# Two decayed-attention layers with a top-8 mixture of experts between them

A Trainium2 kernel in raw Bass, and a series of changes to it. Each change is traced through the code, then its result is given.

Layer 0 works through eight batches of 256 rows: the tensor engine forms transposes, projections and scores in PSUM banks, the scalar engine copies transposes and projections out, and the vector engine masks the scores straight from their banks, normalizes rows and selects eight of 64 experts per row. The Pool scatters normalized rows into `y_rows`, 512 rows per expert, and the expert phase replaces each expert's rows by its results through two alternating buffers. Layer 1 gathers those results, combines them, and runs gated attention and a feed-forward block, with the last stages of one batch running inside the turn of the next. Each engine follows its own instruction list. Counting semaphores, waited on by value, order the engines, the DMAs and the reuse of buffers.

## The inputs

The reference program's inputs, by name, type and shape:

~~~text
L0_attn_x: float32 [8, 256, 256]
L0_attn_Wqkv: float32 [256, 768]
L0_attn_bqkv: float32 [768]
L0_attn_Wout: float32 [256, 256]
L0_attn_bout: float32 [256]
L0_attn_slopes: float32 [16]
L0_ffn_gate_w: float32 [64, 256]
L0_ffn_w_gate: float32 [64, 96, 256]
L0_ffn_w_up: float32 [64, 96, 256]
L0_ffn_w_down: float32 [64, 256, 96]
L1_attn_slope_rate: float32 [16, 1, 1]
L1_attn_w_qkv: float32 [6144, 256]
L1_attn_w_gate: float32 [2048, 256]
L1_attn_w_out: float32 [256, 2048]
L1_attn_norm_w: float32 [2048]
L1_ffn_w_gate: float32 [1024, 256]
L1_ffn_w_up: float32 [1024, 256]
L1_ffn_w_down: float32 [256, 1024]
~~~

## The kernel

This version passes the check below. Parts that the changes do not touch are left out, as marked.

~~~python
from contextlib import ExitStack
import numpy as np
import concourse.bass as bass
from concourse import mybir
F32 = mybir.dt.float32
F32R = mybir.dt.float32r
BF16 = mybir.dt.bfloat16
I32 = mybir.dt.int32
U32 = mybir.dt.uint32
ALU = mybir.AluOpType
ACT = mybir.ActivationFunctionType
AX = mybir.AxisListType.X
P = 128
NB, SEQ, D = 8, 256, 256
T = NB * SEQ
TB = SEQ // P
DC = D // P
H0, HD0 = 16, 16
G0 = 4
NG = H0 // G0
E, TOPK, FE = 64, 8, 96
CAP = 2 * T * TOPK // E
CT = CAP // P
H1, HD1 = 16, 128
C1 = H1 * HD1
FH = 1024
HJ = FH // P
EPS_LN, EPS_RMS = 1e-5, 1e-6
LOWEST = -3.0e38
VG = C1 // 512
HW, FW = DC * 3 * HD1, DC * 2 * P
OUT_SPLIT = H1 - 2
RING = 4
LAYER0_R_WORDS = 2 * DC * SEQ + 2 * DC * 3 * D
HQ = P // (2 * HD0)
ROW_FILLS = 2 * (CAP // 2) // (H1 * SEQ // D)
# ... lines 37 to 39 left out
EXPERT_WORDS = 2 * (DC * 2 * FE + D) + 4 * CT * D + 2 * CAP
EXPERT_R_WORDS = 4 * (DC * 2 * FE + D) + 4 * DC * CAP + 4 * CAP
W1_WORDS = DC * C1 * 4 + H1 * D + 3 * HJ * D
W1_PIECES = E // 2
DROPPED = 65536.0
SENDS = 4
COMBINE_FROM = E - TOPK + 3
CONSTS = {}
# ... lines 48 to 52 left out
NCONST = _at
# ... lines 54 to 66 left out
class Steps:
    def __init__(self, eng, sem, per, turn):
        self.eng, self.sem, self.per, self.base, self.n = eng, sem, per, turn * per, 0
    def done(self, ins):
        ins.then_inc(self.sem, 1)
        self.n += 1
    def settled(self, alone=None):
        self.eng.wait_ge(self.sem, self.base + self.n)
        if alone is not None:
            self.eng.sem_inc(alone, 1)
    def end(self):
        assert self.n == self.per, (self.n, self.per)
def build(nc, x, consts, ids, w0, b0qk, b0v, w0out, b0out, slopes0, gatew, moe_in, moe_down,
          slopes1, w1, norm1, identity, out,
          xhat_rows, slot_ids, y_rows):
    with ExitStack() as ctx:
        def sb(name, shape, dt=F32):
            return ctx.enter_context(nc.sbuf_tensor(name, shape, dt))
        def sem(name):
            return ctx.enter_context(nc.semaphore(name))
        bank = [ctx.enter_context(nc.psum_tensor(f"bank{i}", [P, 512], F32)) for i in range(8)]
        X = sb("X", [P, T // P, D])
# ... lines 89 to 95 left out
        SLOT = sb("SLOT", [P, NB, TB * TOPK], I32)
        WGT = sb("WGT", [P, NB, TB * TOPK])
# ... lines 98 to 103 left out
        mv = sb("mv", [P, TB, 2])
        mv2 = sb("mv2", [P, TB, 2])
        var = sb("var", [P, TB])
        var2 = sb("var2", [P, TB])
        rstd = sb("rstd", [P, TB])
        rstd2 = sb("rstd2", [P, TB])
        half = sb("half", [P, T // P])
        rows = sb("rows", [P, TB * RING, D])
        sidx = sb("sidx", [P, TB * TOPK], I32)
        wcur = sb("wcur", [P, TB * TOPK])
        def region(tensor):
            at = [0]
            def take(shape, dt=F32):
# ... lines 117 to 128 left out
        def stage(*tensors):
            with ExitStack() as own:
                takes = [region(own.enter_context(nc.sbuf_tensor(name, [P, words], dt)))
# ... lines 132 to 136 left out
        WF = take([HJ, FW + D])
# ... lines 138 to 144 left out
        PX = [take_s([DC, HQ, 2, SEQ]) for _ in range(2)]
        PJ = [take([HQ, DC, 2, P]) for _ in range(2)]
# ... lines 147 to 154 left out
        GW = take([DC, E])
# ... lines 156 to 184 left out
        WE = DC * 2 * FE
# ... lines 186 to 198 left out
        PD = [take([3, P]) for _ in range(2)]
# ... lines 200 to 205 left out
        xh4 = xh3
        NAMES = """
        x_first x_loaded ident_loaded consts_loaded small_loaded w0_loaded w0o_loaded norm_loaded nslope_ready decay0_exp
        decay1_exp decay0_ready decay1_ready bf_ready cleared_v half_ready
        a_w0hi a_w0lo a_xlo a_bqz
        a_xhat a_xT_ps a_xT a_q_ps a_k_ps a_v_ps a_q a_k a_v a_sc_ps a_prob a_pv_ps a_oT
        a_out_ps a_x1 a_xh2 a_x2T_ps a_x2T a_log_ps a_logit a_ln_steps a_var a_rstd a_ln2_steps a_var2 a_rstd2
        a_sel_steps a_ntop a_exp a_selb a_rank_ps a_pos_steps a_slot_steps a_scat zeros_ready low_rows_cleared high_rows_cleared
        b_x_ps b_xhi b_xlo b_whi b_wlo b_dhi b_dlo
        b_gu_ps b_silu b_h b_hhi b_hlo b_y_ps b_ya b_yb
        l1_loaded w1o_scaled dve_carrier pool_carrier
        d_sidx d_wcur d_comb_steps d_ln3_steps d_var3 d_rstd3 d_xh3 d_x3T_ps d_x3T d_x3lo d_x4lo d_whi d_wlo d_v_ps d_v
        d_qk_ps d_qk d_g_ps d_g d_s_ps d_p d_o_ps d_go d_sq d_ssq d_y_ps d_ssq_ps d_var d_rms d_x3
        d_ln4_steps d_var4 d_rstd4 d_xh4 d_x4T_ps d_x4T d_h_ps d_sg d_h d_hhi d_hlo d_down d_ghi d_glo d_out d_stored
        """.split()
        S = {n: sem(n) for n in NAMES}
# ... lines 222 to 231 left out
        V_USE, F_USE, H_USE, USES = 0, VG, VG + HJ, VG + HJ + H1
# ... lines 233 to 254 left out
        def after(eng, name, value):
            if not isinstance(value, int) or value > 0:
                eng.wait_ge(S[name], value)
        NSMALL = 5
        STATS = ((0, 1), (1, 2), (2, NB))
        B2 = 2
        LASTB = NB - 1
        SENT = 16 * TB * TOPK
        def all_sent(eng):
            for i in range(SENDS):
                eng.wait_ge(a_sent[i], SENT * (NB // SENDS))
        block = ctx.enter_context(nc.Block())
        @block.sync
        def _(sp):
            sp.dma_start(X[:, 0:TB, :], x[:, 0:TB, :]).then_inc(S["x_first"], 16)
            sp.dma_start(ident[:], identity).then_inc(S["ident_loaded"], 16)
            sp.dma_start(cst, consts).then_inc(S["consts_loaded"], 16)
            sp.dma_start(W0, w0).then_inc(S["w0_loaded"], 16)
            sp.dma_start(W0o, w0out).then_inc(S["w0o_loaded"], 16)
            sp.dma_start(GW, gatew).then_inc(S["w0o_loaded"], 16)
            sp.dma_start(nrm[:], norm1).then_inc(S["norm_loaded"], 16)
            sp.wait_ge(S["zeros_ready"], 1)
            n = H1 * SEQ // D
            pieces = y_rows.rearrange("(e h j n) d -> h j e (n d)", h=2, j=ROW_FILLS // 2, n=n)
            for h, done in enumerate(("low_rows_cleared", "high_rows_cleared")):
                for j in range(ROW_FILLS // 2):
                    zeros = D1[E * (j % 2):E * (j % 2 + 1)].rearrange("p a b -> p (a b)")
                    sp.dma_start(pieces[h, j], zeros).then_inc(S[done], 16)
            sp.wait_ge(S["a_pv_ps"], NB * DC)
            def load_expert(e, s):
                after(sp, "b_wlo", e - 1)
                after(sp, "b_dlo", e - 1)
                sp.dma_start(Wraw[s][:, 0:WE], moe_in[bass.ds(e, 1)].rearrange("a p n -> (a p) n")
                             ).then_inc(b_wgu[s], 16)
                sp.dma_start(Wraw[s][0:FE, WE:], moe_down[bass.ds(e, 1)].rearrange("a f d -> (a f) d")
                             ).then_inc(b_wdn[s], 16)
            def store_expert(e, s):
                sp.wait_ge(S["b_ya"], e + 1)
                sp.wait_ge(S["b_yb"], e + 1)
                sp.dma_start(y_rows[bass.ds(e * CAP, CAP), :].rearrange("(p c) d -> p c d", c=CT),
                             yo[s]).then_inc(b_stored[s], 16)
            def expert_step(e, s, more=True):
                if more:
# ... lines 298 to 303 left out
            def load_layer1(i):
                n = W1_WORDS // W1_PIECES
                sp.dma_start(W1[:, bass.ds(i * n, n)], w1[:, bass.ds(i * n, n)]).then_inc(S["l1_loaded"], 16)
            with sp.Fori(0, E // B2 - 2) as i:
                expert_step(i * 2 + 1, 1)
# ... lines 309 to 316 left out
            for s in range(2):
                sp.wait_ge(b_stored[s], 16 * E // 2)
            with sp.Fori(0, NB) as b:
                sp.wait_ge(S["d_out"], b + 1)
                sp.dma_start(out[bass.ds(b * SEQ, SEQ), :].rearrange("(t p) d -> p t d", p=P),
                             x3).then_inc(S["d_stored"], 16)
            sp.wait_ge(S["d_stored"], 16 * NB)
        def a_scatter(pool, b, pairs=range(TB * TOPK)):
            if pairs[0] == 0:
                pool.wait_ge(S["a_scat"], b + 1)
                pool.sem_inc(S["pool_carrier"], 1)
            for c in pairs:
                pool.indirect_dma_start(
                    y_rows, bass.IndirectOffsetOnAxis(ap=scat[b % SENDS][:, c:c + 1].bitcast(U32), axis=0),
                    xh2[b % SENDS][:, c // TOPK, :], None, bounds_check=E * CAP - 1, oob_is_err=False,
                ).then_inc(a_sent[b % SENDS], 16)
        def rsqrt(pool, ready, done, v, r, n):
            pool.wait_ge(S[ready], n)
            pool.tensor_tensor(r, v, half[:, 0:v.shape[-1]], ALU.pow).then_inc(S[done], 1)
        @block.gpsimd
        def _(pool):
            pool.memset(one[:], 1.0)
            pool.memset(half[:], -0.5).then_inc(S["half_ready"], 1)
            pool.memset(D1[:], 0.0).then_inc(S["zeros_ready"], 1)
            pool.wait_ge(S["half_ready"], 1)
            for i, (lo, hi) in enumerate(STATS):
                rsqrt(pool, "a_var", "a_rstd", varA[:, lo * TB:hi * TB], rstdA[:, lo * TB:hi * TB], i + 1)
            def turn(b, back, send):
                if send:
                    if b == 2:
                        pool.wait_ge(S["low_rows_cleared"], 16 * (ROW_FILLS // 2))
                    if b == 3:
                        pool.wait_ge(S["high_rows_cleared"], 16 * (ROW_FILLS // 2))
                    a_scatter(pool, b - 2, range(5))
                if back:
                    rsqrt(pool, "a_var2", "a_rstd2", var2[:], rstd2[:], b)
                if send:
                    a_scatter(pool, b - 2, range(5, TB * TOPK))
            for b in range(NB + 1):
                turn(b, b > 0, b > 1)
            a_scatter(pool, LASTB)
            pool.wait_ge(S["a_slot_steps"], NB * SLOT_STEPS)
            all_sent(pool)
            def load_rows(e, s):
# ... lines 361 to 377 left out
            def gather_rows(b, k):
                if k >= RING:
                    pool.wait_ge(S["d_comb_steps"], b * COMB_STEPS + TB * (k - RING + 1))
                    pool.sem_inc(S["pool_carrier"], 1)
                for t in range(TB):
                    gather_row(column(t, k), row_at(t, k))
            def gather_row(c, at):
                pool.indirect_dma_start(
                    rows[:, at, :], None, y_rows,
                    bass.IndirectOffsetOnAxis(ap=sidx[:, c:c + 1].bitcast(U32), axis=0),
                    bounds_check=E * CAP - 1, oob_is_err=False).then_inc(d_row[c], 16)
            slots_of(0)
            for k in range(TOPK):
                top_expert = E - TOPK + k
                pool.wait_ge(b_stored[0], 16 * (top_expert // 2 + 1))
                pool.wait_ge(b_stored[1], 16 * ((top_expert + 1) // 2))
                gather_rows(0, k)
            rsqrt(pool, "d_var3", "d_rstd3", var[:], rstd[:], 1)
            def dturn(b, ahead, back):
                if back:
                    rsqrt(pool, "d_var", "d_rms", var2[:], rstd2[:], b)
                    rsqrt(pool, "d_var4", "d_rstd4", var2[:], rstd2[:], b)
                if ahead:
                    pool.wait_ge(S["d_comb_steps"], (b + 1) * COMB_STEPS)
                    slots_of(b + 1)
                for h in range(H1):
                    if ahead and h < TOPK:
                        gather_rows(b + 1, h)
                    if ahead and h == 11:
                        rsqrt(pool, "d_var3", "d_rstd3", var[:], rstd[:], b + 2)
                    if h > 0:
                        pool.wait_ge(S["d_sq"], b * H1 + h + 1)
                        if h > 1:
                            pool.wait_ge(S["d_ssq"], b * (H1 - 1) + h - 1)
                        pool.tensor_tensor(ssq, ssq, sq[h % 2], ALU.add).then_inc(S["d_ssq"], 1)
            dturn(0, True, False)
            with pool.Fori(1, LASTB) as b:
# ... lines 415 to 419 left out
        def _(pe):
            def transpose4(dst, src):
                for c in range(DC):
                    for t in range(TB):
                        ins = pe.transpose(dst[:, c * SEQ + t * P:c * SEQ + (t + 1) * P],
                                           src[:, t, c * P:(c + 1) * P], ident[:])
                return ins
            def a_trans(b):
                pe.wait_ge(S["a_xhat"], b + 1)
                after(pe, "a_pos_steps", (b - 2) * POS_STEPS)
                transpose4(bank[0], xhA).then_inc(S["a_xT_ps"], 1)
            def a_query(b):
                pe.wait_ge(S["a_xlo"], b + 1)
                after(pe, "a_x1", b - 1)
                a_feature_major(0, 2).then_inc(S["a_q_ps"], 1)
# ... lines 435 to 456 left out
            def a_out(b):
                pe.wait_ge(S["a_oT"], b + 1)
                pe.wait_ge(S["a_v"], min(b + 2, NB))
                if b == 0:
                    pe.wait_ge(S["w0o_loaded"], 32)
                    pe.wait_ge(S["x_loaded"], 16)
                for t in range(TB):
                    o = bank[2][:, t * D:(t + 1) * D]
# ... lines 465 to 467 left out
                    ins = pe.matmul(o, ident[:], X[:, b * TB + t, :], start=False, stop=True)
                ins.then_inc(S["a_out_ps"], 1)
            def a_scores(b, n):
                if n == 0:
# ... lines 472 to 518 left out
            def turn(b, front, ahead, back):
                if ahead:
                    a_trans(b + 1)
                if front:
                    a_scores(b, 0)
                if back:
                    a_out(b - 1)
                if ahead:
                    a_query(b + 1)
                if front:
                    a_scores(b, 1)
                if ahead:
                    a_key(b + 1)
                if front:
                    a_attend(b, 0)
                    a_scores(b, 2)
                if ahead:
                    a_value(b + 1)
                if back:
                    a_back2(b - 1)
                    a_logits(b - 1)
                if front:
                    a_attend(b, 1)
                if back:
                    a_rank(b - 1)
# ... lines 544 to 554 left out
            def b_trans(e, s):
                pe.wait_ge(b_rows[s], (e - s) * 8 + 16)
                after(pe, "b_xlo", 2 * e)
                for c in range(DC):
                    for t in range(CT):
                        ins = pe.transpose(bank[c][:, t * P:(t + 1) * P], xg[s][:, t, c * P:(c + 1) * P], ident[:])
                ins.then_inc(S["b_x_ps"], 1)
# ... lines 562 to 574 left out
            def b_out(e, s):
                pe.wait_ge(S["b_hlo"], e + 1)
                pe.wait_ge(S["b_dlo"], e + 1)
                for n in range(2):
                    after(pe, "b_ya" if n == 0 else "b_yb", e)
                    for t in range(2):
                        q = 2 * n + t
                        for k, (h, W) in enumerate(((hhi, Whi), (hhi, Wlo), (hlo, Whi))):
                            ins = pe.matmul(bank[6 + n][:, t * D:(t + 1) * D], h[s][0:FE, q * P:(q + 1) * P],
                                            W[s][0:FE, WE:], start=(k == 0), stop=(k == 2))
                    ins.then_inc(S["b_y_ps"], 1)
            def b_pair(i):
                for s in (1, 0):
                    e = i * 2 + (1 if s else 2)
                    b_trans(e + 1, 1 - s)
                    b_hidden(e, s)
                    b_out(e - 1, 1 - s)
            b_trans(0, 0)
            b_trans(1, 1)
            b_hidden(0, 0)
            b_pair(0)
            with pe.Fori(1, E // B2 - 1) as i:
                b_pair(i)
            b_hidden(E - 1, 1)
            b_out(E - 2, 0)
            b_out(E - 1, 1)
            pe.wait_ge(S["b_ya"], E)
            pe.wait_ge(S["b_yb"], E)
            pe.wait_ge(S["l1_loaded"], 16 * W1_PIECES)
            def d_trans3(b):
                pe.wait_ge(S["d_xh3"], b + 1)
                after(pe, "d_x4lo", b - 1)
                after(pe, "d_out", b - 1)
                transpose4(bank[0], xh3).then_inc(S["d_x3T_ps"], 1)
            def d_values(b, tiles):
                for n in tiles:
                    t, g = n % 2, n // 2
                    if n == 0:
                        pe.wait_ge(S["d_x3lo"], b + 1)
                        after(pe, "d_qk", b * H1 - 1)
                    elif n == 1:
                        after(pe, "d_qk", b * H1)
                    elif n == 2:
                        after(pe, "d_p", b * H1)
                    elif n == 4:
                        after(pe, "d_go", b * H1)
                        after(pe, "d_sq", b * H1)
                    elif n >= 6:
                        pe.wait_ge(S["d_v"], b * 8 + n - 5)
                    s = g % 2
                    pe.wait_ge(S["d_whi"], use_number(b, V_USE + g) + 1)
                    for k, (x_, W, c) in enumerate((x_, W, c) for x_, W in (
                            (x3hi, Whi1), (x3lo, Whi1), (x3hi, Wlo1)) for c in range(DC)):
                        if k == 2 * DC:
                            pe.wait_ge(S["d_wlo"], use_number(b, V_USE + g) + 1)
                        ins = pe.matmul(bank[1 + n % 6][:, :], x_[:, c, t * P:(t + 1) * P],
                                        W[s][:, c * 512:(c + 1) * 512], start=(k == 0), stop=(k == 3 * DC - 1))
                    ins.then_inc(S["d_v_ps"], 1)
            def three_passes(outs, use, s, step, hi, lo):
                pe.wait_ge(S["d_whi"], use + 1)
                for n, (out, at) in enumerate(outs):
# ... lines 636 to 672 left out
            def d_project_out(b, h):
                if h < OUT_SPLIT:
                    pe.wait_ge(S["d_glo"], b * OUT_SPLIT + h + 1)
                    terms = [(ghi, Whi1), (ghi, Wlo1), (glo, Whi1)]
                else:
                    pe.wait_ge(S["d_go"], b * H1 + h + 1)
                    terms = [(gD, None)]
                    if isinstance(b, int) and b == 0 and h == OUT_SPLIT:
                        pe.wait_ge(S["w1o_scaled"], 1)
                if h == 0:
                    after(pe, "d_x3", b)
                for t in range(TB):
                    for k, (g, W) in enumerate(terms):
                        ins = pe.matmul(bank[7][:, t * D:(t + 1) * D], g[h % 2][:, t * P:(t + 1) * P],
                                        W[h % 2][:, HW:] if W else out_weights(h),
                                        start=(h == 0 and t == 0 and k == 0), stop=(h == H1 - 1),
                                        skip_group_check=True)
                ins.then_inc(S["d_y_ps"], 1)
# ... lines 691 to 723 left out
            def dturn(b, front, back):
                if back:
                    d_project_out(b - 1, H1 - 1)
                    d_square_sums(b - 1)
                if front:
                    d_values(b, range(2, 6))
                if back:
                    d_trans4(b - 1)
                if front:
                    d_values(b, range(6, 8))
                if back:
                    d_ffn(b - 1)
                if front:
                    if back:
                        pe.wait_ge(S["d_h"], (b - 1) * HJ + 5)
                    d_project(b, 0)
                if back:
                    d_down(b - 1, HJ - 2)
                    if not front:
                        d_down(b - 1, HJ - 1)
                if front:
                    for h in range(H1):
                        d_scores(b, h)
                        if h + 1 < H1:
                            d_project(b, h + 1)
                        if back and h == 0:
                            d_down(b - 1, HJ - 1)
                        if h + 1 == H1 - 1 and not (isinstance(b, int) and b == LASTB):
                            d_trans3(b + 1)
                        v_ahead = h == H1 - 1 and not (isinstance(b, int) and b == LASTB)
                        if v_ahead:
                            d_values(b + 1, range(1))
                        d_attend(b, h)
                        if h:
                            d_project_out(b, h - 1)
                        if v_ahead:
                            d_values(b + 1, range(1, 2))
            d_trans3(0)
            d_values(0, range(2))
            dturn(0, True, False)
            dturn(1, True, True)
            with pe.Fori(2, LASTB) as b:
                dturn(b, True, True)
            dturn(LASTB, True, True)
            dturn(NB, False, True)
        @block.scalar
        def _(act):
            act.dma_start(slope[:, 0:H0], slopes0.partition_broadcast(P)).then_inc(S["small_loaded"], 16)
            act.dma_start(slope[:, H0:], slopes1.partition_broadcast(P)).then_inc(S["small_loaded"], 16)
            act.dma_start(bqk, b0qk).then_inc(S["small_loaded"], 16)
            act.dma_start(bv, b0v.partition_broadcast(P)).then_inc(S["small_loaded"], 16)
            act.dma_start(bo, b0out.partition_broadcast(P)).then_inc(S["small_loaded"], 16)
            act.dma_start(X[:, TB:, :], x[:, TB:, :]).then_inc(S["x_loaded"], 16)
            def decay(l, dst, done, heads):
                for h in heads:
                    n = l * H0 + h
                    ins = nc.scalar.activation(dst[:, h, :], dist, ACT.Exp, scale=nslope[:, n:n + 1])
                    if h % 4 == 3:
                        ins.then_inc(S[done], 1)
# ... lines 783 to 786 left out
            def copy(dst, src, ready, n, done):
                act.wait_ge(S[ready], n)
                nc.scalar.activation(dst, src, ACT.Copy).then_inc(S[done], 1)
            def split(a, n=DC):
                return a.rearrange("p (a b) -> p a b", a=n)
            def a_xT(b):
                after(act, "a_v_ps", b)
                copy(xAhi, split(bank[0][:, :]), "a_xT_ps", b + 1, "a_xT")
            def a_x1(b):
                copy(X[:, b * TB:(b + 1) * TB, :], split(bank[2][:, :]), "a_out_ps", b + 1, "a_x1")
            def a_query(b):
                act.wait_ge(S["a_q_ps"], b + 1)
                after(act, "a_sc_ps", (b - 1) * 3 * HQ)
                for m in range(DC):
                    for odd in range(2):
                        ins = nc.scalar.activation(qz[b % 2][:, m, odd, :], bank[2][:, m * SEQ:(m + 1) * SEQ],
                                                   ACT.Identity, bias=bqz[:, m, odd:odd + 1],
                                                   scale=parity[:, odd:odd + 1])
                ins.then_inc(S["a_q"], 1)
# ... lines 806 to 834 left out
            def turn(b, front, ahead, back):
                if ahead:
                    a_xT(b + 1)
                if back:
                    a_x1(b - 1)
                if ahead:
                    a_query(b + 1)
                    a_keys(b + 1)
                    a_vals(b + 1)
                if back:
                    a_back2(b - 1)
                    a_exp(b - 1)
                if front:
                    a_oT(b)
# ... lines 849 to 858 left out
            for b in range(NB + 1):
                turn(b, b < NB, b + 1 < NB, b > 0)
            act.wait_ge(S["high_rows_cleared"], 16 * (ROW_FILLS // 2))
            decay(1, D1, "decay1_exp", range(H1))
            act.wait_ge(S["a_slot_steps"], NB * SLOT_STEPS)
# ... lines 864 to 880 left out
            def b_hidden(e, s):
                after(act, "b_y_ps", 2 * e - 2)
                copy(hhi[s][0:FE, :], hB[s][0:FE, :], "b_h", e + 1, "b_hhi")
            def b_result(e, s):
                if not isinstance(e, int) or e >= 2:
                    act.wait_ge(b_stored[s], (e - s) * 8)
                copy(yo[s][:, 0:2, :], split(bank[6][:, :]), "b_y_ps", 2 * e + 1, "b_ya")
            def b_pair(i):
# ... lines 889 to 913 left out
            def split_weights(turn, i):
                W = raw_weights(i)
                nc.scalar.activation(Whi1[i % 2][:, 0:W.shape[1]], W, ACT.Copy).then_inc(S["d_whi"], 1)
# ... lines 917 to 919 left out
            def d_high3(b):
                after(act, "d_g_ps", b * H1)
                copy(x3hi, split(bank[0][:, :]), "d_x3T_ps", b + 1, "d_x3T")
            def d_front(b, back, tiles):
                for n in tiles:
                    t, g = n % 2, n // 2
                    if back and n == 6:
                        d_high4(b - 1)
                    act.wait_ge(S["d_v_ps"], b * 8 + n + 1)
                    nc.scalar.activation(vD[:, t, g * 512:(g + 1) * 512], bank[1 + n % 6][:, :],
                                         ACT.Silu).then_inc(S["d_v"], 1)
                    if t == TB - 1:
                        refill(b, V_USE + g, True, back)
# ... lines 933 to 960 left out
            def d_silu(b, h):
# ... lines 962 to 968 left out
                else:
                    act.wait_ge(S["d_glo"], b * OUT_SPLIT + h - 1)
                nc.scalar.activation(gD[h % 2], bank[5 + h % 2][:, 0:SEQ], ACT.Tanh, scale=0.5).then_inc(S["d_g"], 1)
            def d_square(b, h):
                if h == 0:
# ... lines 974 to 981 left out
            def dturn(b, front, back):
                if front:
                    d_front(b, back, range(1, 8))
                if back:
                    d_back(b - 1, front)
                if front:
                    d_silu(b, 0)
                    for h in range(H1):
                        d_refill(b, h, back)
                        if 0 < h <= OUT_SPLIT:
                            d_high_gated(b, h - 1)
                        if h + 1 < H1:
                            d_silu(b, h + 1)
                        if h + 1 == H1 - 1 and not (isinstance(b, int) and b == LASTB):
                            d_high3(b + 1)
                        if h == H1 - 1 and not (isinstance(b, int) and b == LASTB):
                            d_front(b + 1, True, range(1))
                        d_square(b, h)
            act.wait_ge(S["l1_loaded"], 16 * W1_PIECES)
            for i in range(2):
                split_weights(0, V_USE + i)
            d_high3(0)
            d_front(0, False, range(1))
            act.wait_ge(S["w1o_scaled"], 1)
            dturn(0, True, False)
            dturn(1, True, True)
            with act.Fori(2, LASTB) as b:
                dturn(b, True, True)
            dturn(LASTB, True, True)
            dturn(NB, False, True)
        @block.vector
        def _(dve):
# ... lines 1014 to 1016 left out
            def decay(dst, ready, done, groups):
                for g in groups:
                    hs = slice(4 * g, 4 * g + 4)
                    dve.wait_ge(S[ready], g + 1)
                    nc.vector.tensor_tensor(dst[:, hs, :], dst[:, hs, :],
                                            causal.unsqueeze(1).broadcast_to([P, 4, SEQ]),
                                            ALU.mult).then_inc(S[done], 1)
            def variances(src, bn_, mv_, var_, steps_sem, per, turn, var_done):
                st = Steps(dve, S[steps_sem], per, turn)
                for t in range(TB):
                    st.done(nc.vector.bn_stats(bn_[:, t, :], src(t)))
                st.settled(S["dve_carrier"])
                for t in range(TB):
                    st.done(nc.vector.bn_aggr(mv_[:, t, :], bn_[:, t, :]))
                st.settled()
                st.end()
                nc.vector.tensor_scalar(var_[:], mv_[:, :, 1], EPS_LN, None, ALU.add).then_inc(S[var_done], 1)
            def scale_rows(src, dst, mv_, rstd_, turn, rstd_done, free, done):
                for name, n in free:
                    after(dve, name, n)
                dve.wait_ge(S[rstd_done], turn + 1)
                for t in range(TB):
                    ins = nc.vector.tensor_scalar(dst[:, t, :], src(t), mv_[:, t, 0:1], rstd_[:, t:t + 1],
                                                  ALU.subtract, ALU.mult)
                ins.then_inc(S[done], 1)
            def normalize(src, dst, bn_, mv_, var_, rstd_, steps_sem, per, turn, var_done, rstd_done, free, done):
                variances(src, bn_, mv_, var_, steps_sem, per, turn, var_done)
                scale_rows(src, dst, mv_, rstd_, turn, rstd_done, free, done)
            def xtile(b, t):
                return X[:, b * TB + t, :] if isinstance(b, int) else \
                    X[:, bass.ds(b * TB + t, 1), :].rearrange("p a d -> p (a d)")
            def a_stats(i):
                lo, hi = (n * TB for n in STATS[i])
                for t in range(lo, hi):
                    nc.vector.bn_stats(bnA[:, t, :], X[:, t, :]).then_inc(S["a_ln_steps"], 1)
                for t in range(lo, hi):
                    if t == lo:
                        dve.wait_ge(S["a_ln_steps"], lo + hi)
                        dve.sem_inc(S["dve_carrier"], 1)
                    nc.vector.bn_aggr(mvA[:, t, :], bnA[:, t, :]).then_inc(S["a_ln_steps"], 1)
                dve.wait_ge(S["a_ln_steps"], 2 * hi)
                nc.vector.tensor_scalar(varA[:, lo:hi], mvA[:, lo:hi, 1], EPS_LN, None, ALU.add
                                        ).then_inc(S["a_var"], 1)
            def a_norm(b):
                after(dve, "a_xT_ps", b)
                dve.wait_ge(S["a_rstd"], min(b + 1, len(STATS)))
                for t in range(TB):
                    n = b * TB + t
                    ins = nc.vector.tensor_scalar(xhA[:, t, :], X[:, n, :], mvA[:, n, 0:1], rstdA[:, n:n + 1],
                                                  ALU.subtract, ALU.mult)
                ins.then_inc(S["a_xhat"], 1)
            def low_part(dst, src, hi):
                return nc.vector.tensor_tensor(dst, src, hi.bitcast(F32), ALU.subtract)
            def a_xlo(b):
                dve.wait_ge(S["a_xT"], b + 1)
                after(dve, "a_v_ps", b)
                low_part(xAlo, bank[0][:, :].rearrange("p (a b) -> p a b", a=DC), xAhi).then_inc(S["a_xlo"], 1)
            def a_mask(b, n):
                for g in range(HQ):
# ... lines 1076 to 1080 left out
                    if g == 0 and b > 1:
                        dve.wait_ge(S["a_pv_ps"], (b - 2) * DC + (1 if n == 0 else 2))
                    dve.wait_ge(S["a_sc_ps"], (3 * b + n) * HQ + g + 1)
                    if n == 1:
                        d = D0.rearrange("p (m u) i -> p m u i", m=DC)[:, :, 2 * g:2 * g + 2, 0:P]
                        nc.vector.tensor_tensor(PJ[b % 2][:, g, :, :, :],
                                                bank[3 + g][:, :].rearrange("p (m r i) -> p m r i", m=DC, r=2), d,
                                                ALU.mult).then_inc(S["a_prob"], 1)
                    else:
                        nc.vector.tensor_tensor(PX[b % 2][:, n // 2, g, :, :],
                                                bank[3 + g][:, :].rearrange("p (r i) -> p r i", r=2),
                                                D0[:, h:h + 2, :], ALU.mult).then_inc(S["a_prob"], 1)
            def a_stats2(b):
                dve.wait_ge(S["a_x1"], b + 1)
                variances(lambda t: xtile(b, t), bn2, mv2, var2, "a_ln2_steps", 4, b, "a_var2")
            def a_norm2(b):
                if b >= SENDS:
                    dve.wait_ge(a_sent[b % SENDS], SENT * (b // SENDS))
                scale_rows(lambda t: xtile(b, t), xh2[b % SENDS], mv2, rstd2, b, "a_rstd2", (), "a_xh2")
            def a_select(b):
                st = Steps(dve, S["a_sel_steps"], SEL_STEPS, b)
                dve.wait_ge(S["a_log_ps"], b + 1)
                nc.vector.tensor_copy(logit, bank[0][:, 0:TB * E].rearrange("p (a b) -> p a b", a=TB)
                                      ).then_inc(S["a_logit"], 1)
                dve.wait_ge(S["a_logit"], b + 1)
                dve.sem_inc(S["dve_carrier"], 1)
                for t in range(TB):
                    st.done(nc.vector.max(top[:, t, :], logit[:, t, :]))
                st.settled()
                nc.vector.tensor_scalar(ntop, top[:, :, 0], -1.0, None, ALU.mult).then_inc(S["a_ntop"], 1)
                for t in range(TB):
                    st.done(nc.vector.match_replace(left[:, t, :], top[:, t, :], logit[:, t, :], LOWEST))
# ... lines 1113 to 1118 left out
                nc.vector.tensor_tensor(seen_b[:, 1, :], seen_b[:, 0, :], sel[:, 0, :],
                                        ALU.add).then_inc(S["a_selb"], 1)
            def a_places(b):
                st = Steps(dve, S["a_pos_steps"], POS_STEPS, b)
# ... lines 1123 to 1167 left out
            def a_slots3(b):
                dve.wait_ge(S["a_slot_steps"], (b + 1) * SLOT_STEPS)
                nc.vector.tensor_copy(scat[b % SENDS], wsum).then_inc(S["a_scat"], 1)
            def turn(b, front, ahead, back):
                if ahead:
                    a_xlo(b + 1)
                if front:
                    a_mask(b, 0)
                if back:
                    a_stats2(b - 1)
                if front:
                    a_mask(b, 1)
                if back:
                    a_norm2(b - 1)
                if front:
                    a_mask(b, 2)
                if b == 0:
                    a_stats(2)
                if back:
                    a_select(b - 1)
                    a_places(b - 1)
                    a_slots1(b - 1)
                    a_slots2(b - 1)
                    a_slots3(b - 1)
                if b + 2 < NB:
                    a_norm(b + 2)
            dve.wait_ge(S["x_first"], 16)
            a_stats(0)
            a_norm(0)
            dve.wait_ge(S["small_loaded"], 16 * NSMALL)
            nc.vector.tensor_scalar(nslope[:], slope[:], -1.0, None, ALU.mult).then_inc(S["nslope_ready"], 1)
            dve.wait_ge(S["consts_loaded"], 16)
            nc.vector.tensor_tensor(bqz, bqk[:, 0:DC].unsqueeze(2).broadcast_to([P, DC, 2]),
                                    parity.unsqueeze(1).broadcast_to([P, DC, 2]), ALU.mult).then_inc(S["a_bqz"], 1)
            nc.vector.tensor_copy(ones_b[:], ones).then_inc(S["bf_ready"], 1)
            nc.vector.tensor_copy(before_b[:], const("before")).then_inc(S["bf_ready"], 1)
            dve.wait_ge(S["w0_loaded"], 16)
            for i in range(3):
# ... lines 1206 to 1208 left out
                if i == 0:
                    a_xlo(0)
            dve.wait_ge(S["x_loaded"], 16)
            a_stats(1)
            a_norm(1)
# ... lines 1214 to 1217 left out
            def b_copy(e, s):
                after(dve, "b_gu_ps", 2 * e - 2)
                for c in range(DC):
                    dve.wait_ge(S["b_xhi"], 2 * e + c + 1)
                    nc.vector.tensor_tensor(xlo[s][:, c, :], bank[c][:, :], xhi[s][:, c, :].bitcast(F32),
                                            ALU.subtract).then_inc(S["b_xlo"], 1)
            def b_gate_up(e, s):
                dve.wait_ge(S["b_whi"], e + 1)
                after(dve, "b_gu_ps", 2 * e - 2)
                nc.vector.tensor_tensor(Wlo[s][:, 0:WE], Wraw[s][:, 0:WE], Whi[s][:, 0:WE].bitcast(F32),
                                        ALU.subtract).then_inc(S["b_wlo"], 1)
            def b_down(e, s):
                dve.wait_ge(S["b_dhi"], e + 1)
                after(dve, "b_y_ps", 2 * e - 2)
                nc.vector.tensor_tensor(Wlo[s][0:FE, WE:], Wraw[s][0:FE, WE:], Whi[s][0:FE, WE:].bitcast(F32),
                                        ALU.subtract).then_inc(S["b_dlo"], 1)
            def b_mul(e, s):
                dve.wait_ge(S["b_silu"], e + 1)
                dve.wait_ge(S["b_gu_ps"], 2 * e + 2)
                nc.vector.tensor_tensor(hB[s][0:FE, :], hB[s][0:FE, :], bank[3 + 2 * s][0:FE, :],
                                        ALU.mult).then_inc(S["b_h"], 1)
            def b_rest(e, s):
                dve.wait_ge(S["b_hhi"], e + 1)
                after(dve, "b_y_ps", 2 * e - 2)
                nc.vector.tensor_tensor(hlo[s][0:FE, :], hB[s][0:FE, :], hhi[s][0:FE, :].bitcast(F32),
                                        ALU.subtract).then_inc(S["b_hlo"], 1)
            def b_result(e, s):
                if not isinstance(e, int) or e >= 2:
# ... lines 1246 to 1299 left out
            def split_weights(turn, i):
                W = raw_weights(i)
                dve.wait_ge(S["d_whi"], use_number(turn, i) + 1)
                low_part(Wlo1[i % 2][:, 0:W.shape[1]], W, Whi1[i % 2][:, 0:W.shape[1]]).then_inc(S["d_wlo"], 1)
# ... lines 1304 to 1362 left out
            def dturn(b, ahead, front, back):
                if back:
                    d_mean_square(b - 1)
                if front:
                    refill(b, V_USE, True, back)
                if back:
                    d_residual(b - 1)
                if front:
                    for g in range(1, VG - 1):
                        refill(b, V_USE + g, True, back)
                if back:
                    d_low4(b - 1)
                if front:
                    refill(b, V_USE + VG - 1, True, back)
                if back:
                    d_ffn(b - 1, front)
                    if not front:
                        d_result(b - 1)
                if front:
                    for h in range(H1):
                        d_mask(b, h)
                        if 0 < h <= OUT_SPLIT:
                            dve.wait_ge(S["d_ghi"], b * OUT_SPLIT + h)
                            low_part(glo[(h - 1) % 2], gD[(h - 1) % 2], ghi[(h - 1) % 2]).then_inc(S["d_glo"], 1)
                        refill(b, H_USE + h, True, back)
                        if back and h == 0:
                            d_result(b - 1)
                        if ahead and h == 1:
                            d_weights(b + 1)
                        if ahead and 2 <= h < 2 + TOPK:
                            d_combine(b + 1, h - 2)
                        if ahead and h == 11:
                            d_norm3(b + 1)
                        if ahead and h == H1 - 2:
                            d_low3(b + 1)
                        d_gate(b, h)
# ... lines 1399 to 1402 left out
            for h in range(H1):
                ins = nc.vector.tensor_scalar(out_weights(h), out_weights(h), nrm[:, h:h + 1], 0.5,
                                              ALU.mult, ALU.mult)
            ins.then_inc(S["w1o_scaled"], 1)
            dturn(0, True, True, False)
            dturn(1, True, True, True)
            with dve.Fori(2, LASTB) as b:
                dturn(b, True, True, True)
            dturn(LASTB, False, True, True)
            dturn(NB, False, False, True)
SLOT1_STEPS, SLOT_STEPS = 6, 12
POS_STEPS = 5
SEL_STEPS = 5
COMB_STEPS = TB * TOPK
def _chunks(a):
    return np.ascontiguousarray(a.reshape(-1, P, a.shape[1]).transpose(1, 0, 2))
def kernel(**inputs):
    import concourse.bacc as _bacc
    from concourse.bass_utils import run_bass_kernel_spmd as _run
    a = {k: np.asarray(v) for k, v in inputs.items()}
# ... lines 1423 to 1456 left out
    for name, v in ins.items():
        v = np.ascontiguousarray(v)
        arrays[f"in_{name}"] = v
        args.append(nc.dram_tensor(f"in_{name}", v.shape, mybir.dt.from_np(v.dtype), kind="ExternalInput").ap())
    args.append(nc.dram_tensor("out_0", (T, D), F32, kind="ExternalOutput").ap())
    args.append(nc.dram_tensor("xhat_rows", (T, D), F32, kind="Internal").ap())
    args.append(nc.dram_tensor("slot_ids", (E * CAP, 1), I32, kind="Internal").ap())
    args.append(nc.dram_tensor("y_rows", (E * CAP, D), F32, kind="Internal").ap())
# ... lines 1465 to 1468 left out
~~~

## The check

Each version is built for the chip and then run in the instruction-level simulator with its race detector on. The run must end, and the outputs must be finite and agree with the reference within bounds. A version can fail by a data race (a PSUM bank conflict among them), a semaphore race, a deadlock, NaN or inf, wrong values, a read of memory that it has not written, or a refusal by the build. The simulator fills memory that was never written with NaN and refuses most reads of bytes that still belong to an earlier tile.

## Change 1, to the kernel above

~~~diff
--- before.py
+++ after.py
@@ -424,6 +424,9 @@
                         ins = pe.transpose(dst[:, c * SEQ + t * P:c * SEQ + (t + 1) * P],
                                            src[:, t, c * P:(c + 1) * P], ident[:])
                 return ins
+            def keep_warm(scratch, n):
+                for _ in range(n):
+                    pe.matmul(scratch[:, 0:P], ident[:], ident[:], start=True, stop=True)
             def a_trans(b):
                 pe.wait_ge(S["a_xhat"], b + 1)
                 after(pe, "a_pos_steps", (b - 2) * POS_STEPS)
@@ -589,6 +592,8 @@
                     b_trans(e + 1, 1 - s)
                     b_hidden(e, s)
                     b_out(e - 1, 1 - s)
+            all_sent(pe)
+            keep_warm(bank[6], 22)
             b_trans(0, 0)
             b_trans(1, 1)
             b_hidden(0, 0)
@@ -727,8 +732,12 @@
                     d_square_sums(b - 1)
                 if front:
                     d_values(b, range(2, 6))
+                else:
+                    keep_warm(bank[3], 20)
                 if back:
                     d_trans4(b - 1)
+                if not front:
+                    keep_warm(bank[3], 7)
                 if front:
                     d_values(b, range(6, 8))
                 if back:
@@ -758,7 +767,10 @@
                             d_project_out(b, h - 1)
                         if v_ahead:
                             d_values(b + 1, range(1, 2))
+            pe.wait_ge(S["d_comb_steps"], COMB_STEPS)
+            keep_warm(bank[7], 15)
             d_trans3(0)
+            keep_warm(bank[7], 6)
             d_values(0, range(2))
             dturn(0, True, False)
             dturn(1, True, True)
@@ -1183,14 +1195,14 @@
                     a_mask(b, 2)
                 if b == 0:
                     a_stats(2)
+                if b + 2 < NB:
+                    a_norm(b + 2)
                 if back:
                     a_select(b - 1)
                     a_places(b - 1)
                     a_slots1(b - 1)
                     a_slots2(b - 1)
                     a_slots3(b - 1)
-                if b + 2 < NB:
-                    a_norm(b + 2)
             dve.wait_ge(S["x_first"], 16)
             a_stats(0)
             a_norm(0)
~~~

The change adds dummy `keep_warm` matmuls on the tensor engine into `bank[6]`, `bank[7]` and `bank[3]`, with waits before two of them, and moves `a_norm(b + 2)` ahead of `a_select` in the vector engine's `turn`. Two things are to be checked: whether each scratch bank holds nothing still to be read when `keep_warm` writes it, and whether the waits of `a_norm(b + 2)` can be met at its earlier place.

`a_mask` reads `bank[3 + g]` for g up to 3, `bank[6]` included, ahead of the last `a_slots3`. Each batch's 16 scatters wait for its `a_scat` and add 256, two batches per semaphore, so `all_sent(pe)` at 512 covers all eight. `bank[7]` is released by `b_yb` at 64, waited for just above. In earlier turns `d_values(b, range(2, 6))` overwrites `bank[3]` at the same point, guarded by `d_p`. In turn 8, `d_project_out(7, 15)` has waited for `d_go` at 128, and `d_mask(7, 15)` precedes that `d_gate`. `b_out` and `d_project_out` begin with `start` true, which discards what the dummies left in banks 6 and 7.

`a_norm(b + 2)` waits for `a_xT_ps` at b + 2. `a_xlo(b + 1)`, heading the same turn, already waited for `a_xT` at b + 2, raised only after that `a_xT_ps`; `xhA` is therefore free too. The `a_rstd` threshold is at most 3, and the Pool raises it three times. Its third input, `a_stats(2)`, still precedes `a_norm(2)` in turn 0. Both waits are met without `a_select(b - 1)`. The earlier `a_xhat` does not let `a_trans(b + 2)` overwrite `bank[0]` too soon, because that transpose also waits for `a_pos_steps` at b * `POS_STEPS`, which `a_places(b - 1)` completes after `a_select(b - 1)` has copied its logits.

Verdict: it passes the check.

Result: the version passed the check.

## Change 2, on top of change 1

~~~diff
--- before.py
+++ after.py
@@ -107,6 +107,8 @@
         var2 = sb("var2", [P, TB])
         rstd = sb("rstd", [P, TB])
         rstd2 = sb("rstd2", [P, TB])
+        seed = sb("seed", [P, TB])
+        root = sb("root", [P, TB])
         half = sb("half", [P, T // P])
         rows = sb("rows", [P, TB * RING, D])
         sidx = sb("sidx", [P, TB * TOPK], I32)
@@ -209,7 +211,7 @@
         decay1_exp decay0_ready decay1_ready bf_ready cleared_v half_ready
         a_w0hi a_w0lo a_xlo a_bqz
         a_xhat a_xT_ps a_xT a_q_ps a_k_ps a_v_ps a_q a_k a_v a_sc_ps a_prob a_pv_ps a_oT
-        a_out_ps a_x1 a_xh2 a_x2T_ps a_x2T a_log_ps a_logit a_ln_steps a_var a_rstd a_ln2_steps a_var2 a_rstd2
+        a_out_ps a_x1 a_xh2 a_x2T_ps a_x2T a_log_ps a_logit a_ln_steps a_var a_rstd a_ln2_steps a_var2 a_logvar2 a_seed2 a_root_steps a_rstd2
         a_sel_steps a_ntop a_exp a_selb a_rank_ps a_pos_steps a_slot_steps a_scat zeros_ready low_rows_cleared high_rows_cleared
         b_x_ps b_xhi b_xlo b_whi b_wlo b_dhi b_dlo
         b_gu_ps b_silu b_h b_hhi b_hlo b_y_ps b_ya b_yb
@@ -347,11 +349,7 @@
                         pool.wait_ge(S["low_rows_cleared"], 16 * (ROW_FILLS // 2))
                     if b == 3:
                         pool.wait_ge(S["high_rows_cleared"], 16 * (ROW_FILLS // 2))
-                    a_scatter(pool, b - 2, range(5))
-                if back:
-                    rsqrt(pool, "a_var2", "a_rstd2", var2[:], rstd2[:], b)
-                if send:
-                    a_scatter(pool, b - 2, range(5, TB * TOPK))
+                    a_scatter(pool, b - 2)
             for b in range(NB + 1):
                 turn(b, b > 0, b > 1)
             a_scatter(pool, LASTB)
@@ -806,6 +804,11 @@
                 copy(xAhi, split(bank[0][:, :]), "a_xT_ps", b + 1, "a_xT")
             def a_x1(b):
                 copy(X[:, b * TB:(b + 1) * TB, :], split(bank[2][:, :]), "a_out_ps", b + 1, "a_x1")
+            def a_seed(b):
+                act.wait_ge(S["a_var2"], b + 1)
+                nc.scalar.activation(seed[:], var2[:], ACT.Ln).then_inc(S["a_logvar2"], 1)
+                act.wait_ge(S["a_logvar2"], b + 1)
+                nc.scalar.activation(seed[:], seed[:], ACT.Exp, scale=-0.5).then_inc(S["a_seed2"], 1)
             def a_query(b):
                 act.wait_ge(S["a_q_ps"], b + 1)
                 after(act, "a_sc_ps", (b - 1) * 3 * HQ)
@@ -851,6 +854,9 @@
                     a_x1(b - 1)
                 if ahead:
                     a_query(b + 1)
+                if back:
+                    a_seed(b - 1)
+                if ahead:
                     a_keys(b + 1)
                     a_vals(b + 1)
                 if back:
@@ -1105,7 +1111,27 @@
             def a_stats2(b):
                 dve.wait_ge(S["a_x1"], b + 1)
                 variances(lambda t: xtile(b, t), bn2, mv2, var2, "a_ln2_steps", 4, b, "a_var2")
+            def a_root(b):
+                st = Steps(dve, S["a_root_steps"], ROOT_STEPS, b)
+                dve.wait_ge(S["a_seed2"], b + 1)
+                st.done(nc.vector.tensor_tensor(root[:], seed[:], seed[:], ALU.mult))
+                st.settled()
+                st.done(nc.vector.scalar_tensor_tensor(out=root[:], in0=root[:], scalar=-0.5, in1=var2[:],
+                                                       op0=ALU.mult, op1=ALU.mult))
+                st.settled()
+                st.done(nc.vector.scalar_tensor_tensor(out=root[:], in0=root[:], scalar=1.5, in1=seed[:],
+                                                       op0=ALU.add, op1=ALU.mult))
+                st.settled()
+                st.done(nc.vector.tensor_tensor(rstd2[:], root[:], root[:], ALU.mult))
+                st.settled()
+                st.done(nc.vector.scalar_tensor_tensor(out=rstd2[:], in0=rstd2[:], scalar=-0.5, in1=var2[:],
+                                                       op0=ALU.mult, op1=ALU.mult))
+                st.settled()
+                st.end()
+                nc.vector.scalar_tensor_tensor(out=rstd2[:], in0=rstd2[:], scalar=1.5, in1=root[:],
+                                               op0=ALU.add, op1=ALU.mult).then_inc(S["a_rstd2"], 1)
             def a_norm2(b):
+                a_root(b)
                 if b >= SENDS:
                     dve.wait_ge(a_sent[b % SENDS], SENT * (b // SENDS))
                 scale_rows(lambda t: xtile(b, t), xh2[b % SENDS], mv2, rstd2, b, "a_rstd2", (), "a_xh2")
@@ -1425,6 +1451,7 @@
 SLOT1_STEPS, SLOT_STEPS = 6, 12
 POS_STEPS = 5
 SEL_STEPS = 5
+ROOT_STEPS = 5
 COMB_STEPS = TB * TOPK
 def _chunks(a):
     return np.ascontiguousarray(a.reshape(-1, P, a.shape[1]).transpose(1, 0, 2))
~~~

The change replaces the Pool's `rsqrt` for `rstd2` with a Scalar-engine seed, computed by `Ln` and `Exp`, and two Newton steps on the Vector engine in `a_root`. Two things are to be checked: whether the `a_var2` wait in `a_seed(b - 1)` can be met before `a_keys(b + 1)` is issued, and whether every reuse of `seed`, `root`, `var2` and `rstd2` is ordered after the accesses it depends on.

`a_seed(b - 1)` waits for `a_var2` at b, raised by `a_stats2(b - 1)`. Ahead of that the vector engine runs `a_xlo(b + 1)`, needing `a_xT` at b + 2, and `a_mask(b, 0)`, needing batch b's scores; `a_stats2` needs `a_x1` at b. On the scalar engine `a_xT(b + 1)` and `a_x1(b - 1)` precede `a_seed`, and batch b's queries, keys and values were issued a turn earlier. Batch b + 1's keys and values and the rest of that turn's scalar work stand behind the wait; `a_stats2(b - 1)` needs none of it, so the wait is met.

`Exp` waits for `a_logvar2`, and `a_root` for `a_seed2`, by which time `Ln` has read `var2`. Five steps match `ROOT_STEPS`, and `st.settled()` follows each. Hence `seed` and `var2` are read out before the next turn's `a_stats2` rewrites `var2` and releases `Ln` to rewrite `seed`. The sixth operation reads `root`, completes `rstd2` and raises `a_rstd2`; `scale_rows` waits for b + 1 of it. The next `a_root` stands behind the `st.settled()` waits of the next `a_stats2`; these wait for instructions that follow `scale_rows` in the vector engine's queue, strict FIFO by the Trainium skill's page "PSUM — Partial Sum Buffer", and so cover `scale_rows` too.

Verdict: it passes the check.

Result: the version passed the check.

## Change 3, on top of change 1

~~~diff
--- before.py
+++ after.py
@@ -273,13 +273,6 @@
             sp.dma_start(W0o, w0out).then_inc(S["w0o_loaded"], 16)
             sp.dma_start(GW, gatew).then_inc(S["w0o_loaded"], 16)
             sp.dma_start(nrm[:], norm1).then_inc(S["norm_loaded"], 16)
-            sp.wait_ge(S["zeros_ready"], 1)
-            n = H1 * SEQ // D
-            pieces = y_rows.rearrange("(e h j n) d -> h j e (n d)", h=2, j=ROW_FILLS // 2, n=n)
-            for h, done in enumerate(("low_rows_cleared", "high_rows_cleared")):
-                for j in range(ROW_FILLS // 2):
-                    zeros = D1[E * (j % 2):E * (j % 2 + 1)].rearrange("p a b -> p (a b)")
-                    sp.dma_start(pieces[h, j], zeros).then_inc(S[done], 16)
             sp.wait_ge(S["a_pv_ps"], NB * DC)
             def load_expert(e, s):
                 after(sp, "b_wlo", e - 1)
@@ -337,16 +330,11 @@
         def _(pool):
             pool.memset(one[:], 1.0)
             pool.memset(half[:], -0.5).then_inc(S["half_ready"], 1)
-            pool.memset(D1[:], 0.0).then_inc(S["zeros_ready"], 1)
             pool.wait_ge(S["half_ready"], 1)
             for i, (lo, hi) in enumerate(STATS):
                 rsqrt(pool, "a_var", "a_rstd", varA[:, lo * TB:hi * TB], rstdA[:, lo * TB:hi * TB], i + 1)
             def turn(b, back, send):
                 if send:
-                    if b == 2:
-                        pool.wait_ge(S["low_rows_cleared"], 16 * (ROW_FILLS // 2))
-                    if b == 3:
-                        pool.wait_ge(S["high_rows_cleared"], 16 * (ROW_FILLS // 2))
                     a_scatter(pool, b - 2, range(5))
                 if back:
                     rsqrt(pool, "a_var2", "a_rstd2", var2[:], rstd2[:], b)
~~~

The change removes the memset of `D1`, the DMAs that write zeros from it over `y_rows`, and the Pool's two waits for those DMAs. Two things are to be checked: whether every row of `y_rows` that an expert loads has been written beforehand, and whether every remaining wait on `low_rows_cleared` or `high_rows_cleared` still has increments that satisfy it.

`CAP` is 2 * 2048 * 8 / 64 = 512, so `y_rows` holds 64 * 512 = 32768 rows. `a_scatter` sends 16 DMAs of 128 rows for each of eight batches, 16384 rows at most. `store_expert` writes a block only after that expert has its result. `b_trans` transposes `xg[s][:, t, ...]` for all `CT` = 4 tiles of 128 partitions, so an expert takes in its full block of 512 rows. At least 16384 of the rows taken in were covered only by the removed zero fills, and they now hold the simulator's NaN.

`ROW_FILLS` is 32. The removed code gave each semaphore 16 fills of 16, or 256. The scalar engine keeps `act.wait_ge(S["high_rows_cleared"], 16 * (ROW_FILLS // 2))`, a wait for 256 ahead of `decay(1, D1, ...)`, and those increments are gone. This second fault parks the scalar engine, but behind all nine layer-0 turns. The scatters therefore still finish, and the Pool passes `all_sent(pool)` to its row loads. A deadlock needs every engine stuck or finished, so NaN rows of `y_rows` are read first.

Verdict: it produces NaN or inf.

Result: the version produced NaN or inf.

~~~text
NonfiniteError: y_rows has 89088 nan elements, 67.96875%
~~~

## Change 4, to the kernel above

~~~diff
--- before.py
+++ after.py
@@ -388,9 +388,6 @@
                     bounds_check=E * CAP - 1, oob_is_err=False).then_inc(d_row[c], 16)
             slots_of(0)
             for k in range(TOPK):
-                top_expert = E - TOPK + k
-                pool.wait_ge(b_stored[0], 16 * (top_expert // 2 + 1))
-                pool.wait_ge(b_stored[1], 16 * ((top_expert + 1) // 2))
                 gather_rows(0, k)
             rsqrt(pool, "d_var3", "d_rstd3", var[:], rstd[:], 1)
             def dturn(b, ahead, back):
@@ -600,6 +597,7 @@
             b_out(E - 1, 1)
             pe.wait_ge(S["b_ya"], E)
             pe.wait_ge(S["b_yb"], E)
+            pe.wait_ge(S["w1o_scaled"], 1)
             pe.wait_ge(S["l1_loaded"], 16 * W1_PIECES)
             def d_trans3(b):
                 pe.wait_ge(S["d_xh3"], b + 1)
@@ -677,8 +675,6 @@
                 else:
                     pe.wait_ge(S["d_go"], b * H1 + h + 1)
                     terms = [(gD, None)]
-                    if isinstance(b, int) and b == 0 and h == OUT_SPLIT:
-                        pe.wait_ge(S["w1o_scaled"], 1)
                 if h == 0:
                     after(pe, "d_x3", b)
                 for t in range(TB):
~~~

The change removes the Pool's `b_stored` waits before `gather_rows(0, k)` and moves the tensor engine's `w1o_scaled` wait from `d_project_out` to before `d_trans3(0)`. Two things are to be checked: whether the vector engine can raise `w1o_scaled` without any result of `d_trans3(0)`, and whether every row of `y_rows` gathered for the first batch has been stored by `store_expert` before the gather reads it.

The vector engine raises `w1o_scaled` right before `dturn(0, True, True, False)`, and `dturn` calls `d_low3` only for b + 1. Batch 0's low part, derived from the transpose, therefore precedes `w1o_scaled`. With the tensor engine waiting for `w1o_scaled` before `d_trans3(0)`, the two wait for each other. That wait stands behind `b_out(E - 1, 1)`, after the place that fails first.

`RING` is 4, so `gather_rows(0, k)` has no wait for k below 4. `xg` has two slots: expert 63's load refills the one `b_trans(61, 1)` reads. That transpose follows `b_out(58, 0)`, which needs `b_ya` at 58, so expert 57 was copied to `yo[1]`. That copy waited for `b_stored[1]` at (57 - 1) * 8 = 448: odd experts through 55. Expert 57's store makes it 464, which the removed lines required from k = 1 on.

The store is on SP's queue, the gather on the Pool's. The Trainium skill's page "DMA: Bandwidth & Descriptors" lets only a completion semaphore order two DMAs, so the gather races expert 57's store into `y_rows`.

Verdict: it fails with a data race.

Result: the version failed with a data race.

~~~text
RaceCondition: Single-core race (core 0)
READ(y_rows) without proper synchronization with prior op WRITE(y_rows) that updates b_stored1 to 464, but this READ only waited on b_stored1 >= 448. Both are SDMA packets (numbered per (queue, engine) ring, over the whole run, in the order their producers registered them): prior is packets on HWDGE queue of SP (qSPDynamicHW) engines 0,1,2,3,4,5,6,7,8,9,10,11,12,13,14,15 (#247 on engine 0); current is packet #201 on SWDGE queue 0 (qPoolDynamic) engine 8: different DMA queues, and nothing but a waited semaphore orders packets across queues. Remedy: wait the earlier DMA's semaphore before issuin [cut]
[cut]
~~~
